# A change to a kernel

A Trainium2 kernel in Tile for eight cores. Each change is traced through the code before it is run; then its result is given, and at the end why.

## The inputs

From the reference program:

~~~python
kernel_name = 'mk_conv_seq_d2_conv_nchw512_0b164e'
~~~

The reference program's inputs, by name, type and shape, before any split over the cores:

~~~text
x: bfloat16 [8, 512, 32, 32]
L0_conv_gn_gamma: bfloat16 [512]
L0_conv_gn_beta: bfloat16 [512]
L0_conv_wq: bfloat16 [512, 512]
L0_conv_bq: bfloat16 [512]
L0_conv_wk: bfloat16 [512, 512]
L0_conv_bk: bfloat16 [512]
L0_conv_wv: bfloat16 [512, 512]
L0_conv_bv: bfloat16 [512]
L0_conv_wo: bfloat16 [512, 512]
L0_conv_bo: bfloat16 [512]
L0_conv_ln_gamma: bfloat16 [512]
L0_conv_ln_beta: bfloat16 [512]
L1_conv_gn_scale: bfloat16 [512]
L1_conv_gn_bias: bfloat16 [512]
L1_conv_qkv_w: bfloat16 [1536, 512]
L1_conv_qkv_b: bfloat16 [1536]
L1_conv_proj_w: bfloat16 [512, 512]
L1_conv_proj_b: bfloat16 [512]
~~~

## The kernel

This version passes the check below.

~~~python
from collections import deque
import concourse.bass as bass
from concourse import mybir
from concourse.kernels.custom_comms.operand import get_peer_info
from concourse.libnrt import PhysicalAddress, logical_to_physical_core_id
from concourse.masks import make_identity
BF = mybir.dt.bfloat16
F32 = mybir.dt.float32
ALU = mybir.AluOpType
AF = mybir.ActivationFunctionType
ENG = mybir.EngineType
P = 128
C = 512
T = 1024
NT = C // P
GROUPS = [list(range(8))]
def input_shard_spec():
    return {}
class Layer:
    pass
def kernel(tc, ins, outs):
    nc = tc.nc
    out = outs[0]
    with (
        tc.sbuf_pool(name="const", bufs=1) as const,
        tc.sbuf_pool(name="work", bufs=1) as work,
        tc.sbuf_pool(name="pp", bufs=6) as pp,
        tc.sbuf_pool(name="small", bufs=3) as small,
        tc.psum_pool(name="spool", bufs=3) as spool,
        tc.psum_pool(name="apool", bufs=1) as apool,
        tc.psum_pool(name="mpool", bufs=1) as mpool,
        tc.manual_schedule(engines={ENG.PE, ENG.Activation}),
    ):
        _emit(tc, nc, ins, out, const, work, pp, small, spool, apool, mpool)
def _emit(tc, nc, ins, out, const, work, pp, small, spool, apool, mpool):
    xb = work.tile([P, NT, T], BF, name="xb")
    pid = nc.sync.partition_id()
    xin = ins["x"].rearrange("b (ct p) h w -> b ct p (h w)", p=P)
    for ct in range(NT):
        nc.sync.dma_start(out=xb[:, ct, :], in_=xin[bass.ds(pid, 1), ct].rearrange("b p t -> (b p) t"))
    rows = [
        ("L0_conv_gn_gamma", 4), ("L0_conv_gn_beta", 4), ("L0_conv_bq", 4), ("L0_conv_bk", 4),
        ("L0_conv_bv", 4), ("L0_conv_ln_gamma", 4), ("L0_conv_ln_beta", 4),
        ("L1_conv_gn_scale", 4), ("L1_conv_gn_bias", 4), ("L1_conv_qkv_b", 12), ("L1_conv_proj_b", 4),
    ]
    ident = const.tile([P, P], BF, name="ident")
    make_identity(nc, ident[:])
    gmat = const.tile([P, 8, 16], F32, name="gmat")
    nc.gpsimd.memset(gmat[:], 1.0 / 16.0)
    nc.gpsimd.affine_select(out=gmat[:], in_=gmat[:], compare_op=ALU.is_ge, fill=0.0, base=0,
                            pattern=[[-16, 8], [0, 16]], channel_multiplier=1)
    nc.gpsimd.affine_select(out=gmat[:], in_=gmat[:], compare_op=ALU.is_ge, fill=0.0, base=15,
                            pattern=[[16, 8], [0, 16]], channel_multiplier=-1)
    nc.scalar.preload_act_table_set("natural_log_exp_and_others")
    nrow = sum(n for _, n in rows)
    vrows = [const.tile([16, P], BF, name="vrow0"), const.tile([nrow - 16, P], BF, name="vrow1")]
    col = {}
    r0 = 0
    for i, (name, n) in enumerate(rows):
        eng, part, off = (nc.scalar, vrows[0], 0) if i < 4 else (nc.gpsimd, vrows[1], 16)
        eng.dma_start(out=part[r0 - off:r0 - off + n, :], in_=ins[name].rearrange("(n p) -> n p", p=P))
        col[name] = r0
        r0 += n
    bo_row = const.tile([P, C], BF, name="bo_row")
    nc.vector.memset(bo_row[:], 0.0)
    nc.gpsimd.dma_start(out=bo_row[0:1, :], in_=ins["L0_conv_bo"].rearrange("(a n) -> a n", a=1))
    wsrc = [
        ("q0", ins["L0_conv_wq"][:, :]), ("k0", ins["L0_conv_wk"][:, :]),
        ("v0", ins["L0_conv_wv"][:, :]), ("o0", ins["L0_conv_wo"][:, :]),
        ("q1", ins["L1_conv_qkv_w"][0:C, :]), ("k1", ins["L1_conv_qkv_w"][C:2 * C, :]),
        ("v1", ins["L1_conv_qkv_w"][2 * C:3 * C, :]), ("o1", ins["L1_conv_proj_w"][:, :]),
    ]
    wn, wT = {}, {}
    for name, src in wsrc:
        wn[name] = work.tile([P, NT, C], BF, name="wn", bufs=4)
        nc.sync.dma_start(out=wn[name][:], in_=src.rearrange("(ot p) c -> p ot c", p=P))
        wT[name] = work.tile([P, NT, C], BF, name="wT_" + name)
    e0 = const.tile([P, P], BF, name="e0")
    nc.vector.memset(e0[:], 0.0)
    nc.vector.memset(e0[0:1, :], 1.0)
    cols = const.tile([P, nrow], F32, name="cols")
    def cvec(name, i):
        return cols[:, col[name] + i:col[name] + i + 1]
    def cvec4(name, off=0):
        return cols[:, col[name] + off:col[name] + off + 4]
    def ps_big(dt=F32):
        return spool.tile([P, 2, 512] if dt == F32 else [P, 4, 512], dt, name="S")
    def ps_misc(shape, dt=F32):
        return mpool.tile(shape, dt, name="m")
    def transpose_weight(name, evac):
        ps = ps_big(BF)
        for ct in range(NT):
            for ot in range(NT):
                nc.tensor.transpose(ps[:, ct, ot * P:(ot + 1) * P], wn[name][:, ot, ct * P:(ct + 1) * P], ident[:])
        evac(out=wT[name][:], in_=ps[:])
    def load_cols(part):
        c0, n = (0, 16) if part == 0 else (16, nrow - 16)
        psv = mpool.tile([P, n], BF, name="m")
        nc.tensor.transpose(psv[:], vrows[part][:], ident[0:n, 0:n])
        nc.vector.tensor_copy(out=cols[:, c0:c0 + n], in_=psv[:])
    def rsqrt(dst, src):
        lnv = small.tile([P, dst.shape[1]], F32, name="lnv", bufs=4)
        nc.scalar.activation(out=lnv[:], in_=src, func=AF.Ln)
        nc.scalar.activation(out=dst, in_=lnv[:], func=AF.Exp, scale=-0.5)
    def mean_e2(me, stats, ct, nchunk):
        mv = small.tile([P, 2], F32, name="mv", bufs=4)
        nc.vector.bn_aggr(out=mv[:], in_=stats[:, ct, 0:nchunk, :])
        nc.vector.tensor_copy(out=me[:, 0, ct:ct + 1], in_=mv[:, 0:1])
        nc.vector.scalar_tensor_tensor(out=me[:, 1, ct:ct + 1], in0=mv[:, 0:1], scalar=mv[:, 0:1], in1=mv[:, 1:2],
                                       op0=ALU.mult, op1=ALU.add)
    def group_norm(src, dst, me, gamma, beta):
        pg = mpool.tile([P, 2, NT], F32, name="m")
        nc.tensor.matmul(pg[:], gmat[:].rearrange("p a b -> p (a b)"), me[:], start=True, stop=True)
        gm = small.tile([P, 2, NT], F32, name="gm")
        nc.vector.tensor_copy(out=gm[:], in_=pg[:])
        m2 = small.tile([P, NT], F32, name="m2")
        nc.vector.tensor_tensor(out=m2[:], in0=gm[:, 0, :], in1=gm[:, 0, :], op=ALU.mult)
        ve = small.tile([P, NT], F32, name="ve")
        nc.vector.scalar_tensor_tensor(out=ve[:], in0=gm[:, 1, :], scalar=1e-5, in1=m2[:], op0=ALU.add, op1=ALU.subtract)
        rs = small.tile([P, NT], F32, name="rs")
        rsqrt(rs[:], ve[:])
        a = small.tile([P, NT], F32, name="ga")
        nc.vector.tensor_tensor(out=a[:], in0=rs[:], in1=gamma, op=ALU.mult)
        t = small.tile([P, NT], F32, name="gt")
        nc.vector.tensor_tensor(out=t[:], in0=gm[:, 0, :], in1=a[:], op=ALU.mult)
        b = small.tile([P, NT], F32, name="gb")
        nc.vector.tensor_tensor(out=b[:], in0=beta, in1=t[:], op=ALU.subtract)
        for ct in range(NT):
            nc.vector.tensor_scalar(out=dst[:, ct, :], in0=src[:, ct, :], scalar1=a[:, ct:ct + 1], scalar2=b[:, ct:ct + 1],
                                    op0=ALU.mult, op1=ALU.add)
    qt = work.tile([P, NT, T], BF, name="qt")
    kt = work.tile([P, NT, T], BF, name="kt")
    vx = work.tile([P, 8, 8, 65], BF, name="vx")
    nc.vector.memset(vx[:, :, :, 64:65], 1.0)
    ctxT = work.tile([P, NT, T], BF, name="ctxT")
    def run_layer(xn, w, biasq, biask, biasv, scale, on_range, tail, before_v):
        done = set()
        queue = deque()
        def gen_qk(dst, wt, bias, p, h):
            ps = ps_misc([P, 512])
            for ct in range(NT):
                nc.tensor.matmul(ps[:], wt[:, ct, p * P:(p + 1) * P], xn[:, ct, h * 512:(h + 1) * 512],
                                 start=ct == 0, stop=ct == NT - 1)
                if ct == NT - 1:
                    nc.vector.tensor_scalar(out=dst[:, p, h * 512:(h + 1) * 512], in0=ps[:], scalar1=bias(p), scalar2=None, op0=ALU.add)
                yield 1.0
        def lead_qk(dst, wt, bias, p, evac):
            ps = ps_big()
            for h in range(2):
                for ct in range(NT):
                    nc.tensor.matmul(ps[:, h, :], wt[:, ct, p * P:(p + 1) * P], xn[:, ct, h * 512:(h + 1) * 512],
                                     start=ct == 0, stop=ct == NT - 1)
            o = dst[:, p, :].rearrange("p (a b) -> p a b", a=2)
            if evac == 0:
                nc.vector.tensor_scalar(out=o, in0=ps[:], scalar1=bias(p), scalar2=None, op0=ALU.add)
            else:
                nc.scalar.activation(out=o, in_=ps[:], func=AF.Identity, bias=bias(p))
        def lead_v(k2, evac):
            ps = ps_big()
            for e in range(2):
                k = 2 * k2 + e
                for ct in range(NT):
                    nc.tensor.matmul(ps[:, e, :], xn[:, ct, k * P:(k + 1) * P], wT["v" + w][:, ct, :], start=ct == 0, stop=ct == NT - 1)
            o = vx[:, 2 * k2:2 * k2 + 2, :, 0:64]
            i = ps[:].rearrange("p e (h d) -> p e h d", d=64)
            if evac == 0:
                nc.vector.tensor_copy(out=o, in_=i)
            else:
                nc.scalar.copy(out=o, in_=i)
        def gen_ctxT(parts):
            ps = ps_misc([P, 2, 256], BF)
            for n, (ctx, p, q) in enumerate(parts):
                for j in range(2):
                    nc.tensor.transpose(ps[:, n, j * P:(j + 1) * P], ctx[:, 2 * j:2 * j + 2, :].rearrange("p a b -> p (a b)"), ident[:])
                    if n == len(parts) - 1 and j == 1:
                        for m, (_, pm, qm) in enumerate(parts):
                            nc.vector.tensor_scalar(out=ctxT[:, pm, qm * 256:(qm + 1) * 256], in0=ps[:, m, :], scalar1=biasv(pm),
                                                    scalar2=None, op0=ALU.add)
                    yield 0.25
        def push(key, gen):
            queue.append((key, gen))
        def step():
            key, gen = queue[0]
            try:
                return next(gen)
            except StopIteration:
                queue.popleft()
                done.add(key)
                return 0.0
        def need(key):
            while key not in done:
                assert queue, key
                step()
        def fill(budget):
            while queue and budget > 0:
                c = step()
                if c == 0.0:
                    break
                budget -= c
        lead_qk(qt, wT["q" + w], biasq, 0, 0)
        lead_qk(kt, wT["k" + w], biask, 0, 1)
        before_v()
        for k2 in range(4):
            lead_v(k2, k2 % 2)
        for h in range(2):
            done.update({("q", 0, h), ("k", 0, h)})
        for k in range(8):
            done.add(("v", k))
        for p in range(1, 4):
            push(("k", p, 0), gen_qk(kt, wT["k" + w], biask, p, 0))
            push(("k", p, 1), gen_qk(kt, wT["k" + w], biask, p, 1))
            push(("q", p, 0), gen_qk(qt, wT["q" + w], biasq, p, 0))
        for p in range(1, 4):
            push(("q", p, 1), gen_qk(qt, wT["q" + w], biasq, p, 1))
        jobs = [(p, q) for p in range(4) for q in range(2)]
        jobs += [(p, q) for q in range(2, 4) for p in range(4)]
        units = [(p, q, u) for p, q in jobs for u in range(4)]
        ptile = {}
        acc = {}
        pend = []
        def emit_s(i):
            p, q, u = units[i]
            need(("q", p, q // 2))
            need(("k", p, u // 2))
            s = ps_big()
            for e in range(2):
                for h in range(2):
                    k = 2 * u + e
                    nc.tensor.matmul(s[:, h, e * 256:(e + 1) * 256], kt[h * 64:(h + 1) * 64, p, k * P:(k + 1) * P],
                                     qt[h * 64:(h + 1) * 64, p, q * 256:(q + 1) * 256], start=True, stop=True,
                                     tile_position=(h * 64, 0), skip_group_check=True)
            pt = pp.tile([P, 2, 2, 256], BF, name="pt")
            nc.scalar.activation(out=pt[:].rearrange("p a b c -> p a (b c)"), in_=s[:], func=AF.Exp, scale=scale)
            ptile[i] = pt
        def emit_av(i):
            p, q, u = units[i]
            pt = ptile.pop(i)
            if u == 0:
                acc[0] = apool.tile([P, 4, 65], F32, name="acc")
            a = acc[0]
            for e in range(2):
                k = 2 * u + e
                need(("v", k))
                for j in range(4):
                    qc, h = j // 2, j % 2
                    nc.tensor.matmul(a[:, j, :], pt[:, h, e, qc * P:(qc + 1) * P], vx[:, k, 2 * p + h, :],
                                     start=(k == 0 and j == 0), stop=(k == 7), skip_group_check=True)
            if u == 3:
                r = small.tile([P, 4, 1], F32, name="r")
                nc.vector.reciprocal(out=r[:], in_=a[:, :, 64:65])
                ctx = small.tile([P, 4, 64], BF, name="ctx", bufs=10)
                nc.vector.tensor_tensor(out=ctx[:], in0=a[:, :, 0:64], in1=r[:].broadcast_to([P, 4, 64]), op=ALU.mult)
                pend.append((ctx, p, q))
                if len(pend) == 2 or (q == 3 and p >= 2):
                    push(("c", p, q), gen_ctxT(pend[:]))
                    pend.clear()
                if p == 3:
                    if q == 1:
                        on_range(push, 0, 512)
                    elif q == 2:
                        on_range(push, 512, 768)
        emit_s(0)
        emit_s(1)
        n = len(units)
        for g in range(n // 2):
            for i in (2 * g + 2, 2 * g + 3):
                if i < n:
                    emit_s(i)
            emit_av(2 * g)
            emit_av(2 * g + 1)
            if g < n // 2 - 2:
                fill(4.0)
            elif g == n // 2 - 2:
                while queue:
                    step()
                finish = tail()
        while queue:
            step()
        finish()
    stats0 = work.tile([P, NT, 2, 6], F32, name="stats0")
    me0 = work.tile([P, 2, NT], F32, name="me0")
    junk = work.tile([P, T], BF, name="junk")
    for ct in (0, 2):
        nc.scalar.activation(out=junk[:], in_=xb[:, ct, :], func=AF.Identity, scale=1.0 / T, accum_out=me0[:, 0, ct:ct + 1])
        nc.scalar.activation(out=junk[:], in_=xb[:, ct, :], func=AF.Square, scale=1.0 / 32.0, accum_out=me0[:, 1, ct:ct + 1])
    for ct in (1, 3):
        for j in range(2):
            nc.vector.bn_stats(out=stats0[:, ct, j, :], in_=xb[:, ct, j * 512:(j + 1) * 512])
        mean_e2(me0, stats0, ct, 2)
    load_cols(0)
    transpose_weight("q0", nc.scalar.copy)
    transpose_weight("k0", nc.vector.tensor_copy)
    xn = work.tile([P, NT, T], BF, name="xn")
    group_norm(xb, xn, me0, cvec4("L0_conv_gn_gamma"), cvec4("L0_conv_gn_beta"))
    xres = xb
    def before_v0():
        transpose_weight("v0", nc.scalar.copy)
        load_cols(1)
        transpose_weight("o0", nc.scalar.copy)
        for ct in range(NT):
            nc.gpsimd.tensor_scalar(out=xres[:, ct, :], in0=xb[:, ct, :], scalar1=cvec("L0_conv_ln_beta", ct), scalar2=None, op0=ALU.add)
    x1 = work.tile([P, NT, T], BF, name="x1")
    stats1 = work.tile([P, NT, 4, 6], F32, name="stats1")
    def ln_rows(ps, t, on_act=False):
        st = small.tile([P, 6], F32, name="lst")
        nc.vector.bn_stats(out=st[:], in_=ps)
        mv = small.tile([P, 2], F32, name="lmv")
        nc.vector.bn_aggr(out=mv[:], in_=st[:])
        ve = small.tile([P, 1], F32, name="lve")
        nc.vector.tensor_scalar(out=ve[:], in0=mv[:, 1:2], scalar1=1e-5, scalar2=None, op0=ALU.add)
        rs = small.tile([P, 1], F32, name="lrs")
        rsqrt(rs[:], ve[:])
        y = small.tile([P, 512], BF, name="ly", bufs=8)
        if on_act:
            nm = small.tile([P, 1], F32, name="lnm")
            nc.vector.tensor_scalar(out=nm[:], in0=mv[:, 0:1], scalar1=rs[:], scalar2=-1.0, op0=ALU.mult, op1=ALU.mult)
            nc.scalar.activation(out=y[:], in_=ps, func=AF.Identity, scale=rs[:], bias=nm[:])
        else:
            nc.vector.tensor_scalar(out=y[:], in0=ps, scalar1=mv[:, 0:1], scalar2=rs[:], op0=ALU.subtract, op1=ALU.mult)
        ys[t] = y
    def gen_proj0(t):
        ps = ps_misc([P, 512])
        for ct in range(NT):
            nc.tensor.matmul(ps[:], ctxT[:, ct, t * P:(t + 1) * P], wT["o0"][:, ct, :], start=ct == 0, stop=False)
            yield 1.0
        nc.tensor.matmul(ps[:], e0[:], bo_row[:], start=False, stop=True)
        ln_rows(ps[:], t)
        yield 1.0
    def tail0():
        ps = ps_big()
        for e in range(2):
            t = 6 + e
            nc.tensor.matmul(ps[:, e, :], e0[:], bo_row[:], start=True, stop=False)
            for ct in range(3):
                nc.tensor.matmul(ps[:, e, :], ctxT[:, ct, t * P:(t + 1) * P], wT["o0"][:, ct, :], start=False, stop=False)
        def finish():
            for e in range(2):
                t = 6 + e
                nc.tensor.matmul(ps[:, e, :], ctxT[:, 3, t * P:(t + 1) * P], wT["o0"][:, 3, :], start=False, stop=True)
            for name in ("q1", "k1"):
                transpose_weight(name, nc.scalar.copy)
            for e in range(2):
                ln_rows(ps[:, e, :], 6 + e, on_act=e == 0)
            for _ in gen_ln0(768, 1024):
                pass
        return finish
    ys = {}
    def gen_ln0(t0, t1):
        ps = ps_misc([P, NT, 256], BF)
        for ct in range(NT):
            for j in range(2):
                y = ys[t0 // P + j]
                nc.tensor.transpose(ps[:, ct, j * P:(j + 1) * P], y[:, ct * P:(ct + 1) * P], ident[:])
                if ct == NT - 1 and j == 1:
                    for c in range(NT):
                        nc.vector.scalar_tensor_tensor(out=x1[:, c, t0:t1], in0=ps[:, c, :], scalar=cvec("L0_conv_ln_gamma", c),
                                                       in1=xres[:, c, t0:t1], op0=ALU.mult, op1=ALU.add)
                    for c in range(NT):
                        nc.vector.bn_stats(out=stats1[:, c, t0 // 256, :], in_=x1[:, c, t0:t1])
                yield 0.25
    def on_range0(push, t0, t1):
        for a in range(t0, t1, 256):
            for t in range(a // P, a // P + 2):
                push(("p", t), gen_proj0(t))
            push(("l", a), gen_ln0(a, a + 256))
    run_layer(xn, "0", lambda p: cvec("L0_conv_bq", p), lambda p: cvec("L0_conv_bk", p), lambda p: cvec("L0_conv_bv", p),
              64.0 ** -0.25, on_range0, tail0, before_v0)
    transpose_weight("v1", nc.scalar.copy)
    xn1 = work.tile([P, NT, T], BF, name="xn")
    me1 = work.tile([P, 2, NT], F32, name="me1")
    for ct in range(NT):
        mean_e2(me1, stats1, ct, 4)
    group_norm(x1, xn1, me1, cvec4("L1_conv_gn_scale"), cvec4("L1_conv_gn_bias"))
    def before_v1():
        transpose_weight("o1", nc.vector.tensor_copy)
    ranges = [(0, 512), (512, 768), (768, 1024)]
    ov = out.rearrange("b (m p) h w -> b p m (h w)", p=P)
    def gen_proj1(o, m, t0, t1):
        ps = ps_misc([P, t1 - t0])
        for ct in range(NT):
            nc.tensor.matmul(ps[:], wT["o1"][:, ct, m * P:(m + 1) * P], ctxT[:, ct, t0:t1], start=ct == 0, stop=ct == NT - 1)
            if ct == NT - 1:
                nc.vector.scalar_tensor_tensor(out=o[:, m, :], in0=ps[:], scalar=cvec("L1_conv_proj_b", m),
                                               in1=x1[:, m, t0:t1], op0=ALU.add, op1=ALU.add)
                if m == 3:
                    gather(o, t0, t1)
            yield (t1 - t0) / 512.0
    every = {t0: work.tile([P, 7, NT, t1 - t0], BF, name=f"every{t0}") for t0, t1 in ranges}
    for t0, t1 in ranges:
        nc.gpsimd.memset(every[t0][:], 0.0)
    def chip_peer(arm, rank):
        node = arm.node_id_4
        return PhysicalAddress.from_phys(logical_to_physical_core_id(arm.logical - arm.logical % 8 + rank, node), node_id=node)
    with tc.collective(replica_groups=GROUPS, shared_outs=[every[t0][:] for t0, _ in ranges], sems=len(ranges)) as cc:
        def gather(o, t0, t1):
            i = ranges.index((t0, t1))
            for arm in tc.SwitchCoreId([ENG.Pool], n=256):
                rank = arm.logical % 8
                if rank == 0:
                    if i == 0:
                        cc.wait_entry_barrier(synchronizes=[every[a][:] for a, _ in ranges])
                    inc = sum(get_peer_info(chip_peer(arm, r), arm.pa).peer_dma_mask.bit_count() for r in range(1, 8))
                    cc.wait_inc(cc.sems[i], inc, acquire=[every[t0][:]])
                else:
                    to = get_peer_info(arm.pa, chip_peer(arm, 0))
                    cc.remote_dma(every[t0][:, rank - 1], o[:], remote_sem=cc.sems[i], pid=to.peer_pid,
                                  routing_id=to.peer_routing_id, dma_engine_mask=to.peer_dma_mask)
            nc.sync.dma_start(out=ov[0, :, :, t0:t1], in_=o[:])
            for b in range(1, 8):
                nc.sync.dma_start(out=ov[b, :, :, t0:t1], in_=every[t0][:, b - 1, :, :])
        def on_range1(push, t0, t1):
            o = work.tile([P, NT, t1 - t0], BF, name=f"o{t0}")
            for m in range(NT):
                push(("p", m, t0), gen_proj1(o, m, t0, t1))
        def tail1():
            t0, t1 = 768, 1024
            o = work.tile([P, NT, t1 - t0], BF, name=f"o{t0}")
            pb = ps_big()
            ps = pb[:].rearrange("p a (b c) -> p (a b) c", b=2)
            for ct in range(3):
                for m in range(NT):
                    nc.tensor.matmul(ps[:, m, :], wT["o1"][:, ct, m * P:(m + 1) * P], ctxT[:, ct, t0:t1],
                                     start=(ct == 0 and m % 2 == 0), stop=False, skip_group_check=True)
            def finish():
                for m in range(NT):
                    nc.tensor.matmul(ps[:, m, :], wT["o1"][:, 3, m * P:(m + 1) * P], ctxT[:, 3, t0:t1], start=False, stop=True,
                                     skip_group_check=True)
                for m in range(NT):
                    nc.vector.scalar_tensor_tensor(out=o[:, m, :], in0=ps[:, m, :], scalar=cvec("L1_conv_proj_b", m),
                                                   in1=x1[:, m, t0:t1], op0=ALU.add, op1=ALU.add)
                gather(o, t0, t1)
            return finish
        run_layer(xn1, "1", lambda p: cvec("L1_conv_qkv_b", p), lambda p: cvec("L1_conv_qkv_b", 4 + p),
                  lambda p: cvec("L1_conv_qkv_b", 8 + p), 0.125, on_range1, tail1, before_v1)
~~~

## The check

Each version is built for the chip and then run in the instruction-level simulator with its race detector on. The run must end, and the outputs must be finite and agree with the reference within bounds. A version can fail by a data race, a semaphore race, a deadlock, NaN or inf, wrong values, a read of memory that it has not written, or a refusal by the build. The simulator fills memory that was never written with NaN and refuses most reads of bytes that still belong to an earlier tile. Tile gives a tile its slot at its first write; tiles of one tag take their slots in the order in which the code first writes them, while other ready work may be reordered; a deadlock over slots is found when the kernel is built. The race detector takes semaphore waits and drains, with what follows from them, as order. Queue order serves between TensorE's matmuls and transposes, except in the row-tile case below; on another engine it does not order a compute instruction's write after an earlier compute instruction's read, whatever the distance. It also counts as data races, when nothing orders them, two engines on one PSUM bank and 32-partition quadrant, reads included; two matmuls from different row tiles of one tiling mode into one bank and quadrant; and two Pool instructions in which different Q7 cores both read or both write the same 16 partitions, the cores being counted from each operand's start partition. A wait on an engine's compute instruction covers its earlier compute instructions. Most reads of SBUF or PSUM bytes last written under another tensor's name are refused, padding included.

## Change 1, to the kernel above

~~~diff
--- before.py
+++ after.py
@@ -1,3 +1,4 @@
+import math
 from collections import deque
 import concourse.bass as bass
 from concourse import mybir
@@ -13,25 +14,167 @@
 C = 512
 T = 1024
 NT = C // P
+RMIN, RMAX = math.exp(-64.0), math.exp(40.0)
 GROUPS = [list(range(8))]
+def _rsqrt(nc, small, dst, src):
+    lnv = small.tile([P, dst.shape[1]], F32, name="lnv", bufs=4)
+    nc.scalar.activation(out=lnv[:], in_=src, func=AF.Ln)
+    nc.scalar.activation(out=dst, in_=lnv[:], func=AF.Exp, scale=-0.5)
+def _mean_e2(nc, small, me, stats, ct, nchunk):
+    mv = small.tile([P, 2], F32, name="mv", bufs=4)
+    nc.vector.bn_aggr(out=mv[:], in_=stats[:, ct, 0:nchunk, :])
+    nc.vector.tensor_copy(out=me[:, 0, ct:ct + 1], in_=mv[:, 0:1])
+    nc.vector.scalar_tensor_tensor(out=me[:, 1, ct:ct + 1], in0=mv[:, 0:1], scalar=mv[:, 0:1], in1=mv[:, 1:2],
+                                   op0=ALU.mult, op1=ALU.add)
+def _group_norm(nc, small, mpool, gmat, src, dst, me, gamma, beta):
+    pg = mpool.tile([P, 2, NT], F32, name="m")
+    nc.tensor.matmul(pg[:], gmat[:].rearrange("p a b -> p (a b)"), me[:], start=True, stop=True)
+    gm = small.tile([P, 2, NT], F32, name="gm")
+    nc.vector.tensor_copy(out=gm[:], in_=pg[:])
+    m2 = small.tile([P, NT], F32, name="m2")
+    nc.vector.tensor_tensor(out=m2[:], in0=gm[:, 0, :], in1=gm[:, 0, :], op=ALU.mult)
+    ve = small.tile([P, NT], F32, name="ve")
+    nc.vector.scalar_tensor_tensor(out=ve[:], in0=gm[:, 1, :], scalar=1e-5, in1=m2[:], op0=ALU.add, op1=ALU.subtract)
+    rs = small.tile([P, NT], F32, name="rs")
+    _rsqrt(nc, small, rs[:], ve[:])
+    a = small.tile([P, NT], F32, name="ga")
+    nc.vector.tensor_tensor(out=a[:], in0=rs[:], in1=gamma, op=ALU.mult)
+    t = small.tile([P, NT], F32, name="gt")
+    nc.vector.tensor_tensor(out=t[:], in0=gm[:, 0, :], in1=a[:], op=ALU.mult)
+    b = small.tile([P, NT], F32, name="gb")
+    nc.vector.tensor_tensor(out=b[:], in0=beta, in1=t[:], op=ALU.subtract)
+    for ct in range(NT):
+        nc.vector.tensor_scalar(out=dst[:, ct, :], in0=src[:, ct, :], scalar1=a[:, ct:ct + 1], scalar2=b[:, ct:ct + 1],
+                                op0=ALU.mult, op1=ALU.add)
 def input_shard_spec():
     return {}
-class Layer:
-    pass
 def kernel(tc, ins, outs):
     nc = tc.nc
     out = outs[0]
+    with tc.sbuf_pool(name="const", bufs=1) as const:
+        with (
+            tc.sbuf_pool(name="work", bufs=1) as work,
+            tc.sbuf_pool(name="pp", bufs=6) as pp,
+            tc.sbuf_pool(name="small", bufs=3) as small,
+            tc.psum_pool(name="spool", bufs=3) as spool,
+            tc.psum_pool(name="apool", bufs=1) as apool,
+            tc.psum_pool(name="mpool", bufs=1) as mpool,
+            tc.manual_schedule(engines={ENG.PE, ENG.Activation}),
+        ):
+            unsafe, shared = _emit(tc, nc, ins, out, const, work, pp, small, spool, apool, mpool)
+        flag = nc.values_load(unsafe[0:1, 0:1], min_val=0, max_val=1)
+        with tc.If(flag > 0):
+            _careful(tc, nc, ins, out, *shared)
+def _careful(tc, nc, ins, out, wT, cvec, cvec4, ident, gmat, e0, bo_row):
+    xin = ins["x"].rearrange("b (ct p) h w -> b p ct (h w)", p=P)
+    ov = out.rearrange("b (m p) h w -> b p m (h w)", p=P)
     with (
-        tc.sbuf_pool(name="const", bufs=1) as const,
-        tc.sbuf_pool(name="work", bufs=1) as work,
-        tc.sbuf_pool(name="pp", bufs=6) as pp,
-        tc.sbuf_pool(name="small", bufs=3) as small,
-        tc.psum_pool(name="spool", bufs=3) as spool,
-        tc.psum_pool(name="apool", bufs=1) as apool,
-        tc.psum_pool(name="mpool", bufs=1) as mpool,
-        tc.manual_schedule(engines={ENG.PE, ENG.Activation}),
+        tc.sbuf_pool(name="cwork", bufs=1) as work,
+        tc.sbuf_pool(name="csmall", bufs=2) as small,
+        tc.psum_pool(name="cs", bufs=2) as spool,
+        tc.psum_pool(name="ct", bufs=1) as tpool,
+        tc.psum_pool(name="ca", bufs=1) as apool,
+        tc.psum_pool(name="cm", bufs=1) as mpool,
+        tc.For_i(0, 8) as b,
     ):
-        _emit(tc, nc, ins, out, const, work, pp, small, spool, apool, mpool)
+        xb = work.tile([P, NT, T], BF, name="cxb")
+        nc.sync.dma_start(out=xb[:], in_=xin[bass.ds(b, 1)].rearrange("b p ct t -> (b p) ct t"))
+        x1 = work.tile([P, NT, T], BF, name="cx1")
+        xn = work.tile([P, NT, T], BF, name="cxn")
+        qt = work.tile([P, NT, T], BF, name="cqt")
+        kt = work.tile([P, NT, T], BF, name="ckt")
+        v = work.tile([P, 8, C], BF, name="cv")
+        ctxT = work.tile([P, NT, T], BF, name="cctxT")
+        o = work.tile([P, NT, T], BF, name="co")
+        def layer(src, w, gamma, beta, biasq, biask, biasv, scale):
+            stats = small.tile([P, NT, 2, 6], F32, name="cstats")
+            me = small.tile([P, 2, NT], F32, name="cme")
+            for ct in range(NT):
+                for j in range(2):
+                    nc.vector.bn_stats(out=stats[:, ct, j, :], in_=src[:, ct, j * 512:(j + 1) * 512])
+                _mean_e2(nc, small, me, stats, ct, 2)
+            _group_norm(nc, small, mpool, gmat, src, xn, me, gamma, beta)
+            for dst, name, bias in ((qt, "q", biasq), (kt, "k", biask)):
+                for p in range(NT):
+                    ps = spool.tile([P, T], F32, name="cS")
+                    for h in range(2):
+                        for ct in range(NT):
+                            nc.tensor.matmul(ps[:, h * 512:(h + 1) * 512], wT[name + w][:, ct, p * P:(p + 1) * P],
+                                             xn[:, ct, h * 512:(h + 1) * 512], start=ct == 0, stop=ct == NT - 1)
+                    nc.scalar.activation(out=dst[:, p, :], in_=ps[:], func=AF.Identity, bias=bias(p))
+            for k in range(8):
+                ps = mpool.tile([P, C], F32, name="m")
+                for ct in range(NT):
+                    nc.tensor.matmul(ps[:], xn[:, ct, k * P:(k + 1) * P], wT["v" + w][:, ct, :], start=ct == 0, stop=ct == NT - 1)
+                nc.vector.tensor_copy(out=v[:, k, :], in_=ps[:])
+            for t in range(8):
+                pc = apool.tile([P, 8, 64], F32, name="cA")
+                den = small.tile([P, 8, 1], F32, name="cden")
+                for hd in range(8):
+                    p, r = hd // 2, slice(hd % 2 * 64, hd % 2 * 64 + 64)
+                    ps = spool.tile([P, T], F32, name="cS")
+                    for h in range(2):
+                        nc.tensor.matmul(ps[:, h * 512:(h + 1) * 512], qt[r, p, t * P:(t + 1) * P], kt[r, p, h * 512:(h + 1) * 512],
+                                         start=True, stop=True, tile_position=(hd % 2 * 64, 0))
+                    mx = small.tile([P, 1], F32, name="cmx")
+                    nc.vector.tensor_reduce(out=mx[:], in_=ps[:], axis=mybir.AxisListType.X, op=ALU.max)
+                    nm = small.tile([P, 1], F32, name="cnm")
+                    nc.vector.tensor_scalar(out=nm[:], in0=mx[:], scalar1=-scale, scalar2=None, op0=ALU.mult)
+                    pr = small.tile([P, T], BF, name="cP")
+                    nc.scalar.activation(out=pr[:], in_=ps[:], func=AF.Exp, scale=scale, bias=nm[:], accum_out=den[:, hd, :])
+                    pt = tpool.tile([P, 8, P], BF, name="cT")
+                    for k in range(8):
+                        nc.tensor.transpose(pt[:, k, :], pr[:, k * P:(k + 1) * P], ident[:])
+                    prT = small.tile([P, 8, P], BF, name="cPT")
+                    nc.vector.tensor_copy(out=prT[:], in_=pt[:])
+                    for k in range(8):
+                        nc.tensor.matmul(pc[:, hd, :], prT[:, k, :], v[:, k, hd * 64:(hd + 1) * 64],
+                                         start=(k == 0 and hd == 0), stop=k == 7, skip_group_check=True)
+                rd = small.tile([P, 8, 1], F32, name="crd")
+                nc.vector.reciprocal(out=rd[:], in_=den[:])
+                ctx = small.tile([P, 8, 64], BF, name="cctx")
+                nc.vector.tensor_tensor(out=ctx[:], in0=pc[:], in1=rd[:].broadcast_to([P, 8, 64]), op=ALU.mult)
+                pt = mpool.tile([P, NT, P], BF, name="m")
+                for p in range(NT):
+                    nc.tensor.transpose(pt[:, p, :], ctx[:, 2 * p:2 * p + 2, :].rearrange("p a b -> p (a b)"), ident[:])
+                for p in range(NT):
+                    nc.vector.tensor_scalar(out=ctxT[:, p, t * P:(t + 1) * P], in0=pt[:, p, :], scalar1=biasv(p), scalar2=None, op0=ALU.add)
+        layer(xb, "0", cvec4("L0_conv_gn_gamma"), cvec4("L0_conv_gn_beta"), lambda p: cvec("L0_conv_bq", p),
+              lambda p: cvec("L0_conv_bk", p), lambda p: cvec("L0_conv_bv", p), 64.0 ** -0.25)
+        for ct in range(NT):
+            nc.vector.tensor_scalar(out=xb[:, ct, :], in0=xb[:, ct, :], scalar1=cvec("L0_conv_ln_beta", ct), scalar2=None, op0=ALU.add)
+        for t in range(8):
+            ps = mpool.tile([P, C], F32, name="m")
+            for ct in range(NT):
+                nc.tensor.matmul(ps[:], ctxT[:, ct, t * P:(t + 1) * P], wT["o0"][:, ct, :], start=ct == 0, stop=False)
+            nc.tensor.matmul(ps[:], e0[:], bo_row[:], start=False, stop=True)
+            y = small.tile([P, C], BF, name="cy")
+            st = small.tile([P, 6], F32, name="cst")
+            nc.vector.bn_stats(out=st[:], in_=ps[:])
+            mv = small.tile([P, 2], F32, name="cmv")
+            nc.vector.bn_aggr(out=mv[:], in_=st[:])
+            ve = small.tile([P, 1], F32, name="cve")
+            nc.vector.tensor_scalar(out=ve[:], in0=mv[:, 1:2], scalar1=1e-5, scalar2=None, op0=ALU.add)
+            rs = small.tile([P, 1], F32, name="crs")
+            _rsqrt(nc, small, rs[:], ve[:])
+            nc.vector.tensor_scalar(out=y[:], in0=ps[:], scalar1=mv[:, 0:1], scalar2=rs[:], op0=ALU.subtract, op1=ALU.mult)
+            pt = mpool.tile([P, NT, P], BF, name="m")
+            for ct in range(NT):
+                nc.tensor.transpose(pt[:, ct, :], y[:, ct * P:(ct + 1) * P], ident[:])
+            for ct in range(NT):
+                nc.vector.scalar_tensor_tensor(out=x1[:, ct, t * P:(t + 1) * P], in0=pt[:, ct, :], scalar=cvec("L0_conv_ln_gamma", ct),
+                                               in1=xb[:, ct, t * P:(t + 1) * P], op0=ALU.mult, op1=ALU.add)
+        layer(x1, "1", cvec4("L1_conv_gn_scale"), cvec4("L1_conv_gn_bias"), lambda p: cvec("L1_conv_qkv_b", p),
+              lambda p: cvec("L1_conv_qkv_b", 4 + p), lambda p: cvec("L1_conv_qkv_b", 8 + p), 0.125)
+        for m in range(NT):
+            for h in range(2):
+                ps = mpool.tile([P, C], F32, name="m")
+                for ct in range(NT):
+                    nc.tensor.matmul(ps[:], wT["o1"][:, ct, m * P:(m + 1) * P], ctxT[:, ct, h * 512:(h + 1) * 512],
+                                     start=ct == 0, stop=ct == NT - 1)
+                nc.vector.scalar_tensor_tensor(out=o[:, m, h * 512:(h + 1) * 512], in0=ps[:], scalar=cvec("L1_conv_proj_b", m),
+                                               in1=x1[:, m, h * 512:(h + 1) * 512], op0=ALU.add, op1=ALU.add)
+        nc.sync.dma_start(out=ov[bass.ds(b, 1)].rearrange("b p m t -> (b p) m t"), in_=o[:])
 def _emit(tc, nc, ins, out, const, work, pp, small, spool, apool, mpool):
     xb = work.tile([P, NT, T], BF, name="xb")
     pid = nc.sync.partition_id()
@@ -74,7 +217,7 @@
     for name, src in wsrc:
         wn[name] = work.tile([P, NT, C], BF, name="wn", bufs=4)
         nc.sync.dma_start(out=wn[name][:], in_=src.rearrange("(ot p) c -> p ot c", p=P))
-        wT[name] = work.tile([P, NT, C], BF, name="wT_" + name)
+        wT[name] = const.tile([P, NT, C], BF, name="wT_" + name)
     e0 = const.tile([P, P], BF, name="e0")
     nc.vector.memset(e0[:], 0.0)
     nc.vector.memset(e0[0:1, :], 1.0)
@@ -98,41 +241,12 @@
         psv = mpool.tile([P, n], BF, name="m")
         nc.tensor.transpose(psv[:], vrows[part][:], ident[0:n, 0:n])
         nc.vector.tensor_copy(out=cols[:, c0:c0 + n], in_=psv[:])
-    def rsqrt(dst, src):
-        lnv = small.tile([P, dst.shape[1]], F32, name="lnv", bufs=4)
-        nc.scalar.activation(out=lnv[:], in_=src, func=AF.Ln)
-        nc.scalar.activation(out=dst, in_=lnv[:], func=AF.Exp, scale=-0.5)
-    def mean_e2(me, stats, ct, nchunk):
-        mv = small.tile([P, 2], F32, name="mv", bufs=4)
-        nc.vector.bn_aggr(out=mv[:], in_=stats[:, ct, 0:nchunk, :])
-        nc.vector.tensor_copy(out=me[:, 0, ct:ct + 1], in_=mv[:, 0:1])
-        nc.vector.scalar_tensor_tensor(out=me[:, 1, ct:ct + 1], in0=mv[:, 0:1], scalar=mv[:, 0:1], in1=mv[:, 1:2],
-                                       op0=ALU.mult, op1=ALU.add)
-    def group_norm(src, dst, me, gamma, beta):
-        pg = mpool.tile([P, 2, NT], F32, name="m")
-        nc.tensor.matmul(pg[:], gmat[:].rearrange("p a b -> p (a b)"), me[:], start=True, stop=True)
-        gm = small.tile([P, 2, NT], F32, name="gm")
-        nc.vector.tensor_copy(out=gm[:], in_=pg[:])
-        m2 = small.tile([P, NT], F32, name="m2")
-        nc.vector.tensor_tensor(out=m2[:], in0=gm[:, 0, :], in1=gm[:, 0, :], op=ALU.mult)
-        ve = small.tile([P, NT], F32, name="ve")
-        nc.vector.scalar_tensor_tensor(out=ve[:], in0=gm[:, 1, :], scalar=1e-5, in1=m2[:], op0=ALU.add, op1=ALU.subtract)
-        rs = small.tile([P, NT], F32, name="rs")
-        rsqrt(rs[:], ve[:])
-        a = small.tile([P, NT], F32, name="ga")
-        nc.vector.tensor_tensor(out=a[:], in0=rs[:], in1=gamma, op=ALU.mult)
-        t = small.tile([P, NT], F32, name="gt")
-        nc.vector.tensor_tensor(out=t[:], in0=gm[:, 0, :], in1=a[:], op=ALU.mult)
-        b = small.tile([P, NT], F32, name="gb")
-        nc.vector.tensor_tensor(out=b[:], in0=beta, in1=t[:], op=ALU.subtract)
-        for ct in range(NT):
-            nc.vector.tensor_scalar(out=dst[:, ct, :], in0=src[:, ct, :], scalar1=a[:, ct:ct + 1], scalar2=b[:, ct:ct + 1],
-                                    op0=ALU.mult, op1=ALU.add)
     qt = work.tile([P, NT, T], BF, name="qt")
     kt = work.tile([P, NT, T], BF, name="kt")
     vx = work.tile([P, 8, 8, 65], BF, name="vx")
     nc.vector.memset(vx[:, :, :, 64:65], 1.0)
     ctxT = work.tile([P, NT, T], BF, name="ctxT")
+    rall = work.tile([P, 2, 32, 4], F32, name="rall")
     def run_layer(xn, w, biasq, biask, biasv, scale, on_range, tail, before_v):
         done = set()
         queue = deque()
@@ -246,10 +360,11 @@
                     nc.tensor.matmul(a[:, j, :], pt[:, h, e, qc * P:(qc + 1) * P], vx[:, k, 2 * p + h, :],
                                      start=(k == 0 and j == 0), stop=(k == 7), skip_group_check=True)
             if u == 3:
-                r = small.tile([P, 4, 1], F32, name="r")
-                nc.vector.reciprocal(out=r[:], in_=a[:, :, 64:65])
+                n = jobs.index((p, q))
+                r = rall[:, int(w), n, :].rearrange("p (a b) -> p a b", b=1)
+                nc.vector.reciprocal(out=r, in_=a[:, :, 64:65])
                 ctx = small.tile([P, 4, 64], BF, name="ctx", bufs=10)
-                nc.vector.tensor_tensor(out=ctx[:], in0=a[:, :, 0:64], in1=r[:].broadcast_to([P, 4, 64]), op=ALU.mult)
+                nc.vector.tensor_tensor(out=ctx[:], in0=a[:, :, 0:64], in1=r.broadcast_to([P, 4, 64]), op=ALU.mult)
                 pend.append((ctx, p, q))
                 if len(pend) == 2 or (q == 3 and p >= 2):
                     push(("c", p, q), gen_ctxT(pend[:]))
@@ -286,12 +401,12 @@
     for ct in (1, 3):
         for j in range(2):
             nc.vector.bn_stats(out=stats0[:, ct, j, :], in_=xb[:, ct, j * 512:(j + 1) * 512])
-        mean_e2(me0, stats0, ct, 2)
+        _mean_e2(nc, small, me0, stats0, ct, 2)
     load_cols(0)
     transpose_weight("q0", nc.scalar.copy)
     transpose_weight("k0", nc.vector.tensor_copy)
     xn = work.tile([P, NT, T], BF, name="xn")
-    group_norm(xb, xn, me0, cvec4("L0_conv_gn_gamma"), cvec4("L0_conv_gn_beta"))
+    _group_norm(nc, small, mpool, gmat, xb, xn, me0, cvec4("L0_conv_gn_gamma"), cvec4("L0_conv_gn_beta"))
     xres = xb
     def before_v0():
         transpose_weight("v0", nc.scalar.copy)
@@ -309,7 +424,7 @@
         ve = small.tile([P, 1], F32, name="lve")
         nc.vector.tensor_scalar(out=ve[:], in0=mv[:, 1:2], scalar1=1e-5, scalar2=None, op0=ALU.add)
         rs = small.tile([P, 1], F32, name="lrs")
-        rsqrt(rs[:], ve[:])
+        _rsqrt(nc, small, rs[:], ve[:])
         y = small.tile([P, 512], BF, name="ly", bufs=8)
         if on_act:
             nm = small.tile([P, 1], F32, name="lnm")
@@ -369,8 +484,8 @@
     xn1 = work.tile([P, NT, T], BF, name="xn")
     me1 = work.tile([P, 2, NT], F32, name="me1")
     for ct in range(NT):
-        mean_e2(me1, stats1, ct, 4)
-    group_norm(x1, xn1, me1, cvec4("L1_conv_gn_scale"), cvec4("L1_conv_gn_bias"))
+        _mean_e2(nc, small, me1, stats1, ct, 4)
+    _group_norm(nc, small, mpool, gmat, x1, xn1, me1, cvec4("L1_conv_gn_scale"), cvec4("L1_conv_gn_bias"))
     def before_v1():
         transpose_weight("o1", nc.vector.tensor_copy)
     ranges = [(0, 512), (512, 768), (768, 1024)]
@@ -380,14 +495,41 @@
         for ct in range(NT):
             nc.tensor.matmul(ps[:], wT["o1"][:, ct, m * P:(m + 1) * P], ctxT[:, ct, t0:t1], start=ct == 0, stop=ct == NT - 1)
             if ct == NT - 1:
-                nc.vector.scalar_tensor_tensor(out=o[:, m, :], in0=ps[:], scalar=cvec("L1_conv_proj_b", m),
+                nc.vector.scalar_tensor_tensor(out=tokens(o, t0, t1)[:, m, :], in0=ps[:], scalar=cvec("L1_conv_proj_b", m),
                                                in1=x1[:, m, t0:t1], op0=ALU.add, op1=ALU.add)
                 if m == 3:
                     gather(o, t0, t1)
             yield (t1 - t0) / 512.0
-    every = {t0: work.tile([P, 7, NT, t1 - t0], BF, name=f"every{t0}") for t0, t1 in ranges}
+    tlast = ranges[-1][0]
+    def width(t0, t1):
+        return NT * (t1 - t0) + (2 if t0 == tlast else 0)
+    def tokens(t, t0, t1):
+        return t[:, 0:NT * (t1 - t0)].rearrange("p (m t) -> p m t", m=NT)
+    every = {t0: work.tile([P, 7, width(t0, t1)], BF, name=f"every{t0}") for t0, t1 in ranges}
+    ones = const.tile([P, 1], F32, name="ones")
+    nc.vector.memset(ones[:], 1.0)
+    unsafe = const.tile([1, 1], mybir.dt.int32, name="unsafe")
+    def own_flag(o):
+        hi = small.tile([P, 1], F32, name="rhi")
+        lo = small.tile([P, 1], F32, name="rlo")
+        nc.vector.tensor_reduce(out=hi[:], in_=rall[:].rearrange("p a b c -> p (a b c)"), axis=mybir.AxisListType.X, op=ALU.max)
+        nc.vector.tensor_reduce(out=lo[:], in_=rall[:].rearrange("p a b c -> p (a b c)"), axis=mybir.AxisListType.X, op=ALU.min)
+        ok = small.tile([P, 1], F32, name="rok")
+        nc.vector.tensor_scalar(out=ok[:], in0=hi[:], scalar1=RMAX, scalar2=None, op0=ALU.is_le)
+        n = o.shape[1]
+        nc.vector.scalar_tensor_tensor(out=o[:, n - 2:n], in0=lo[:].broadcast_to([P, 2]), scalar=RMIN, in1=ok[:].broadcast_to([P, 2]),
+                                       op0=ALU.is_ge, op1=ALU.mult)
+    def all_flags(o):
+        n = o.shape[1]
+        ok7 = small.tile([P, 1], F32, name="ok7")
+        nc.vector.tensor_reduce(out=ok7[:], in_=every[tlast][:, :, n - 1], axis=mybir.AxisListType.X, op=ALU.min)
+        ok8 = small.tile([P, 1], F32, name="ok8")
+        nc.vector.tensor_tensor(out=ok8[:], in0=ok7[:], in1=o[:, n - 1:n], op=ALU.mult)
+        ps = mpool.tile([1, 1], F32, name="m")
+        nc.tensor.matmul(ps[:], ok8[:], ones[:], start=True, stop=True)
+        nc.vector.tensor_scalar(out=unsafe[:], in0=ps[:], scalar1=127.5, scalar2=None, op0=ALU.is_lt)
     for t0, t1 in ranges:
-        nc.gpsimd.memset(every[t0][:], 0.0)
+        nc.gpsimd.memset(every[t0][:], 1.0)
     def chip_peer(arm, rank):
         node = arm.node_id_4
         return PhysicalAddress.from_phys(logical_to_physical_core_id(arm.logical - arm.logical % 8 + rank, node), node_id=node)
@@ -403,18 +545,18 @@
                     cc.wait_inc(cc.sems[i], inc, acquire=[every[t0][:]])
                 else:
                     to = get_peer_info(arm.pa, chip_peer(arm, 0))
-                    cc.remote_dma(every[t0][:, rank - 1], o[:], remote_sem=cc.sems[i], pid=to.peer_pid,
+                    cc.remote_dma(every[t0][:, rank - 1, :], o[:], remote_sem=cc.sems[i], pid=to.peer_pid,
                                   routing_id=to.peer_routing_id, dma_engine_mask=to.peer_dma_mask)
-            nc.sync.dma_start(out=ov[0, :, :, t0:t1], in_=o[:])
+            nc.sync.dma_start(out=ov[0, :, :, t0:t1], in_=tokens(o, t0, t1))
             for b in range(1, 8):
-                nc.sync.dma_start(out=ov[b, :, :, t0:t1], in_=every[t0][:, b - 1, :, :])
+                nc.sync.dma_start(out=ov[b, :, :, t0:t1], in_=tokens(every[t0][:, b - 1, :], t0, t1))
         def on_range1(push, t0, t1):
-            o = work.tile([P, NT, t1 - t0], BF, name=f"o{t0}")
+            o = work.tile([P, width(t0, t1)], BF, name=f"o{t0}")
             for m in range(NT):
                 push(("p", m, t0), gen_proj1(o, m, t0, t1))
         def tail1():
             t0, t1 = 768, 1024
-            o = work.tile([P, NT, t1 - t0], BF, name=f"o{t0}")
+            o = work.tile([P, width(t0, t1)], BF, name=f"o{t0}")
             pb = ps_big()
             ps = pb[:].rearrange("p a (b c) -> p (a b) c", b=2)
             for ct in range(3):
@@ -426,9 +568,12 @@
                     nc.tensor.matmul(ps[:, m, :], wT["o1"][:, 3, m * P:(m + 1) * P], ctxT[:, 3, t0:t1], start=False, stop=True,
                                      skip_group_check=True)
                 for m in range(NT):
-                    nc.vector.scalar_tensor_tensor(out=o[:, m, :], in0=ps[:, m, :], scalar=cvec("L1_conv_proj_b", m),
+                    nc.vector.scalar_tensor_tensor(out=tokens(o, t0, t1)[:, m, :], in0=ps[:, m, :], scalar=cvec("L1_conv_proj_b", m),
                                                    in1=x1[:, m, t0:t1], op0=ALU.add, op1=ALU.add)
+                own_flag(o)
                 gather(o, t0, t1)
+                all_flags(o)
             return finish
         run_layer(xn1, "1", lambda p: cvec("L1_conv_qkv_b", p), lambda p: cvec("L1_conv_qkv_b", 4 + p),
                   lambda p: cvec("L1_conv_qkv_b", 8 + p), 0.125, on_range1, tail1, before_v1)
+    return unsafe, (wT, cvec, cvec4, ident, gmat, e0, bo_row)
~~~

### Trace

1. Hunks in order.
 - Imports and helpers: `RMIN`/`RMAX` appear; `_rsqrt`, `_mean_e2` and `_group_norm` become module functions taking `small` (`_group_norm` also `mpool`, `gmat`), with the same tags (`lnv`, `mv`, `m`, `gm` and so on).
 - `kernel`: `const` encloses the other pools; after they close, `values_load` reads `unsafe`, and `tc.If(flag > 0)` guards `_careful`.
 - `_careful`: new pools `cwork`, `csmall`, `cs`, `ct`, `ca`, `cm`, and `For_i(0, 8)`.
 - `wT` moves from `work` to `const`.
 - `rall` `[P, 2, 32, 4]` F32 is new in `work`; `emit_av` writes reciprocals into it instead of `r`.
 - Call sites are renamed.
 - `every`/`o` become flat, with 2 extra columns for the 768 range; `tokens`, `width`, `ones`, `unsafe`, `own_flag`, `all_flags` are new; the memset value goes from 0.0 to 1.0.
 - `gather`, `on_range1` and `tail1` use the flat views; `finish` calls `own_flag`, `gather`, `all_flags`; `_emit` returns values.

2. Helpers: does a body differ? `_group_norm` still does one F32 matmul from `gmat` and `me` into tag `m`, then Vector work, with `_rsqrt` on Scalar. Operands and order match the removed closures, and all `_group_norm` call sites pass `nc, small, mpool, gmat`. The removed class `Layer` has no use in the printed code. This hunk changes no instruction.

3. Space. `wT` costs 8 x 4096 = 32768 bytes in either pool. Growth: `rall` 2*32*4*4 = 1024, `every768` 7*1026*2 = 14364 against 14336, `o768` plus 4, and a few [P,1] tiles; `r` goes away.
 Total: const is about 35544. Work is xb 8192, wn 16384, qt/kt 16384, vx 8320, ctxT 8192, rall 1024, stats0/me0 224, junk 2048, xn 8192, x1 8192, stats1/me1 416, every 57372, o 8196, which sums to 143136. pp is 12288. Small is 13312 for `ctx` and `ly` plus roughly 2 KB of small tiles. The sum is near 206 KB decimal against about 212,800 bytes, so about 6.5 KB remains.
 PSUM in the main part is 6 + 1 + 1 banks, unchanged. In `_careful`, `cS` takes 2 banks x 2 and `cT`, `cA`, `m` one each: 7 of 8. Space does not refuse the build.

4. Flat buffers. For t0 = 0, `width` is 4*512 = 2048, and `tokens` takes 0:2048 as 4 x 512. For t0 = 512 it is 1024. For 768 it is 1026, and `tokens` takes 0:1024. `cc.remote_dma(every[t0][:, rank - 1, :], o[:], ...)` moves 1026 columns into 1026 columns. Are columns 1024 and 1025 of `o768` written before that? `own_flag(o)` writes `o[:, n - 2:n]` with n = 1026, and precedes `gather`. The shapes agree.

5. Flags. On core 0, `all_flags` reads `every[tlast][:, :, n - 1]`, shape [P, 7], after `cc.wait_inc(..., acquire=[every[t0][:]])`. On other cores that column holds 1.0 from the Pool memset. `ok8` [P,1] and `ones` [P,1] give a [1,1] F32 product, summing 128 values; below 127.5 sets `unsafe`. TensorE writes PSUM and Vector reads it, as the Trainium skill's PSUM page permits. `unsafe` is in `const`, which is still open at `values_load`. These operands are sound in kind; what they carry depends on `rall`.

6. Who writes `rall`? The writing lines are
 `n = jobs.index((p, q))`
 `r = rall[:, int(w), n, :].rearrange("p (a b) -> p a b", b=1)`
 `nc.vector.reciprocal(out=r, in_=a[:, :, 64:65])`.
 The local `n` does not disturb `n = len(units)` in `run_layer`, since `emit_av` is its own function. `int("0")` and `int("1")` pick the two layers. Each write covers 4 floats, shape [P, 4, 1], matching `a[:, :, 64:65]`.

7. How many indices does `n` take? `jobs = [(p, q) for p in range(4) for q in range(2)]` has 8 entries: (0,0) is 0, (0,1) is 1, (3,1) is 7. `jobs += [(p, q) for q in range(2, 4) for p in range(4)]` adds 8: (0,2) is 8, (3,2) is 11, (0,3) is 12, (3,3) is 15. So `len(jobs)` = 16 and `units` has 64 entries.
 First write: unit 3, n = 0. Middle write: unit 35, (0,2), n = 8. Last write: unit 63, (3,3), n = 15.
 Cross-check: 8 heads x 8 query blocks of 128 = 64 denominators per partition per layer, which is 16 x 4. The dimension of 32 is twice what the loop fills.

8. Does anything else fill indices 16 to 31? The declaration is `rall = work.tile([P, 2, 32, 4], F32, name="rall")`, followed directly by `def run_layer`. The printed code holds memsets for `bo_row`, `e0`, `vx`, `gmat`, `every` and `ones`, none for `rall`. The name `rall` occurs only in the reciprocal line and in `own_flag`. Per layer, 64 floats (256 bytes per partition) are unwritten: byte offsets 256 to 511 and 768 to 1023 of the tile.

9. Does the read skip them? `own_flag` uses `in_=rall[:].rearrange("p a b c -> p (a b c)")` for both the max and the min: 2*32*4 = 256 floats, of which 128 were written. The read covers the gaps on every core, on every run, because `finish` in `tail1` runs unconditionally. `rall` has its own tag in a one-buffer pool, so its gaps are not filled under another name first.
 The simulator fills such bytes with NaN. The unwritten read itself comes before the comparison.

10. `_careful`, briefly. `cS` has two slots of two banks, so neighbouring heads on row tiles 0 and 64 write different banks. `cA` starts its bank once with `start=(k == 0 and hd == 0)`; later heads write disjoint columns and find their bits clear, an idiom the PSUM page of the Trainium skill describes. `den` is filled by `accum_out` for all 8 heads before the reciprocal. Each `m` tile is consumed before its successor. `xb` is shifted in place only after layer 0 has used it. Both the load and the store index `b` through `bass.ds`. No fault surfaces there, though the builder's handling of `For_i(0, 8)` without a step inside `tc.If` is not visible in the printed lines.

11. Weighing. The one certain fault is the `tensor_reduce` in `own_flag` over `rall`, half of whose 32 job slots never get a value because `jobs` has 16 entries. It does not depend on schedule or data. It should be met near the end of layer 1, before the last gather. The forecast is a failure by reading unwritten memory; a report phrased as NaN on the way is the nearest alternative. A build refusal of the conditional part is less likely, and a pass would need the read of the unwritten slots not to be refused.

Verdict before the run: it reads memory that it has not written, or goes out of bounds (chance of passing: 5 in 100).

### Result

The version read memory that it had not written, or went out of bounds.

~~~text
concourse.bass_interp.WorkerFailure: Worker process crashed during simulation: 1 (exit code 1), 2 (exit code 1), 3 (exit code 1), 4 (exit code 1), 5 (exit code 1), 6 (exit code 1), 7 (exit code 1), 8 (exit code 1)
Worker 1 raised RuntimeError: Attempt to read data for sbuf tensor rall_183 (id: 34) accessed memory that's partially uninitialized
(The other workers' errors are in this exception's `raised`, and on stderr.)
~~~

## Trying a fix

Steps 7 to 9 of the trace found this fault. The message's `rall_183`, "partially uninitialized", is the tile whose job dimension is 32 while `jobs` has 16 entries; both reductions in `own_flag` read all 256 floats, 128 of them never written. The dimension has to be 16.

~~~diff
--- before.py
+++ after.py
@@ -247,5 +247,5 @@
     nc.vector.memset(vx[:, :, :, 64:65], 1.0)
     ctxT = work.tile([P, NT, T], BF, name="ctxT")
-    rall = work.tile([P, 2, 32, 4], F32, name="rall")
+    rall = work.tile([P, 2, 16, 4], F32, name="rall")
     def run_layer(xn, w, biasq, biask, biasv, scale, on_range, tail, before_v):
         done = set()
~~~

With 16 slots per layer, the 32 reciprocal writes of 4 floats cover all 128 floats before `own_flag` reads them, and index 15 is the highest used. The tile shrinks by 512 bytes, so space is no risk. What the crash hid is the rest: the flag exchange, the load of `unsafe`, and the branch around `_careful`, which was already built. A race or a wrong flag there is the main remaining doubt. Chance of passing: 77 in 100.

The patched version passed the check.

The run confirms that, with 16 slots, `rall` is fully written before `own_flag` reduces it, and that nothing the crash hid fails this check. It does not show that `_careful` executed, and the patched version was not run on a chip. The patch cures the fault. It adds no order and gives up no part of the change: no job uses the slots it removes.

## Why change 1 failed

The rule that decides the case is the check's: most reads of bytes never written are refused, this reduction's among them. It applies to a whole operand, so a reduction over a tile needs every element of it written first.

Before the change each job had its own `r` tile of shape `[P, 4, 1]`. The reciprocal wrote all of it and only that job's multiply read it, so no count of jobs entered into it.

On a chip (not run) leftover bytes would enter the max and min that set `unsafe`. A zero, for instance, lies below `RMIN` and would send the core into `_careful`. That path recomputes the output, so a spurious branch is what the code shows; a wrong result is not settled.

The trace in hindsight. The forecast was right. Step 7 decided it by counting the jobs against the slots, step 8 found no other writer, and step 9 showed that the reduction spans the gaps. These three steps hold.

Step 10 left open how the builder treats `For_i(0, 8)` inside `tc.If`. The failing program reached simulation, so it was built, and the patched version keeps those lines. Whether `_careful` ever executed there is not shown. Step 3's conclusion that space does not refuse the build is likewise borne out; its byte total is not shown by the runs.

To carry over. When a change collects per-iteration results in one tile and later reduces the whole tile, count the loop's distinct indices against the tile's declared dimension, and look for a memset of any slots left over.
